# A change to a kernel

A Trainium2 kernel in raw Bass. Each change is traced through the code before it is run; then its result is given, and at the end why.

## The inputs

From the reference program:

~~~python
kernel_name = 'mk_adj_resnorm_d2_adj_r2_9432c3'
~~~

The reference program's inputs, by name, type and shape:

~~~text
x: float32 [5120, 64]
adj: float32 [5120, 5120]
L0_gnn_W_u: float32 [64, 64]
L0_gnn_diag_u: float32 [2048]
L0_gnn_par_u: float32 [2]
L0_gnn_W_i: float32 [64, 64]
L0_gnn_diag_i: float32 [3072]
L0_gnn_par_i: float32 [2]
L0_gnn_ln_gamma: float32 [64]
L0_gnn_ln_beta: float32 [64]
L1_gnn_W: float32 [64, 64]
L1_gnn_b: float32 [64]
~~~

## The kernel

This version passes the check below. Lines that stand in the diff are not repeated here, as marked.

~~~python
import concourse.bass as bass
from concourse import mybir
from contextlib import ExitStack
N = 5120
F = 64
P = 128
NB = N // P
JW = 512
JB = JW // P
NJ = N // JW
CB = 4
NQ = NB // CB
GB = 8
NG = NB // GB
RES = 2
# ... lines 16 to 35 stand in the diff
    x_rows = x.rearrange("(b p) f -> p b f", p=P)
    out_rows = out.rearrange("(b p) f -> p b f", p=P)
    adj_rows = adj.rearrange("(b p) j -> p b j", p=P)
    ctx = ExitStack()
    with ctx:
        def sb(name, shape, dt=f32):
            return ctx.enter_context(nc.sbuf_tensor(name, shape, dt))
# ... lines 43 to 91 stand in the diff
        consts_loaded = sem("consts_loaded")
        weights_loaded = sem("weights_loaded")
        slot_loaded = [sem(f"slot_loaded{i}") for i in range(NS)]
        spare_loaded = [sem(f"spare_loaded{i}") for i in range(SPARE)]
# ... lines 96 to 103 stand in the diff
        pool_chain = sem("pool_chain")
        weights_zeroed = sem("weights_zeroed")
        ident_ready = sem("ident_ready")
        fold_ready = sem("fold_ready")
        zeros_ready = sem("zeros_ready")
        ones_ready = sem("ones_ready")
        diagT_done = sem("diagT_done")
        xT_done = sem("xT_done")
        xT_ready = sem("xT_ready")
        xw_done = sem("xw_done")
        e_ready = sem("e_ready")
        z_ready = sem("z_ready")
        residual_ready = sem("residual_ready")
        t_done = sem("t_done")
# ... lines 118 to 125 stand in the diff
        h_read = sem("h_read")
        h_squared = sem("h_squared")
        h_rstd_ready = sem("h_rstd_ready")
        var_ready = sem("var_ready")
        root_ready = sem("root_ready")
        normed = sem("normed")
        x1_ready = sem("x1_ready")
        dinv_sum = sem("dinv_sum")
        dinv_root = sem("dinv_root")
        acc_done = sem("acc_done")
        oT_ready = sem("oT_ready")
        o_turned = sem("o_turned")
        o_read = sem("o_read")
        o_centred = sem("o_centred")
        o_squared = sem("o_squared")
        o_var = sem("o_var")
        o_root = sem("o_root")
        out_ready = sem("out_ready")
        dve_chain = sem("dve_chain")
        finish_chain = sem("finish_chain")
        def feat(v, n=GB):
            return v[:, :].unsqueeze(1).to_broadcast([P, n, F])
        def rows(v, n=GB, f=F):
            return v.unsqueeze(2).to_broadcast([P, n, f])
        def chunk(step, q):
            return slot[(step * NQ + q) % NS]
# ... lines 152 to 159 stand in the diff
                for m in range(RES * NQ)]
        block = ctx.enter_context(nc.Block())
        @block.sync
        def _(sp):
            def load(view, landed, q, J):
                sp.dma_start(view, adj_rows[:, q * CB:(q + 1) * CB, J * JW:(J + 1) * JW]).then_inc(landed, 16)
            for c in range(NJ * NQ):
                if c >= NS:
                    n = c - NS
                    if n % NQ == NQ - 1:
                        sp.wait_ge(t_done, n // NQ + 1)
                    else:
                        sp.wait_ge(chunk_summed, n // NQ * (NQ - 1) + n % NQ + 1)
                    sp.wait_ge(chunk_cut, c - NS + 1)
                load(slot[c % NS][:, :, :], slot_loaded[c % NS], c % NQ, (c // NQ + RES) % NJ)
# ... lines 175 to 183 stand in the diff
                    if k == 1 and q == NQ - 1:
                        sp.wait_ge(acc_done, s + 1)
                    elif k == 1:
                        sp.wait_ge(chunk_swept, m + 1)
                    else:
                        sp.wait_ge(chunk_swept, RES * (NQ - 1) + (k - 2) * RES * NQ + m + 1)
                    sp.dma_start(pair[m], adj_rows[:, m * WB:(m + 1) * WB, k * RES * JW:(k + 1) * RES * JW])\
                      .then_inc(resident(s, q)[1], 16)
        @block.gpsimd
        def _(pool):
            chain = [0]
            def link(ins):
                chain[0] += 1
                ins.then_inc(pool_chain, 1)
                pool.wait_ge(pool_chain, chain[0])
# ... lines 199 to 205 stand in the diff
            nc.gpsimd.memset(zeros[:, :], 0.0).then_inc(zeros_ready, 1)
            link(nc.gpsimd.memset(fold[:, :], 0.0))
            link(put(fold[:, :], 1.0, [[-1, F]], 0))
            put(fold[:, :], 1.0, [[-1, F]], -F).then_inc(fold_ready, 1)
            link(nc.gpsimd.memset(fold_t[:, :], 0.0))
            link(nc.gpsimd.memset(fold_t[:, F - 1:F], -1.0))
            for h in range(2):
                link(put(fold_t[:, 0:F - 1], 1.0, [[-1, F - 1]], -h * F))
                link(put(fold_t[:, F - 1:F], 0.0, [[0, 1]], -(h * F + F - 1)))
                put(fold_t[:, F:F + 1], 1.0, [[0, 1]], -(h * F + F - 1)).then_inc(fold_ready, 1)
                pool.wait_ge(fold_ready, 2 + h)
            pool.wait_ge(consts_loaded, 16 * 7)
            for g in range(NG):
                pool.wait_ge(e_ready, g + 1)
                Xg = X[:, g * GB:(g + 1) * GB, :]
                link(nc.gpsimd.tensor_scalar(Xg, Xg, 2.0, None, ALU.mult))
# ... lines 222 to 234 stand in the diff
                Yg = Y[g % 2][:, :, :]
                pool.wait_ge(h_read, g + 1)
                nc.gpsimd.tensor_tensor(SQ[:, :, :], Yg, Yg, ALU.mult).then_inc(h_squared, 1)
                pool.wait_ge(h_rstd_ready, g + 1)
                link(nc.gpsimd.tensor_tensor(Yg, Yg, rows(h_rstd[g % 2][:, :]), ALU.mult))
                link(nc.gpsimd.tensor_tensor(Yg, Yg, feat(gamma_b), ALU.mult))
                if g == 0:
                    pool.wait_ge(residual_ready, NG)
                nc.gpsimd.tensor_tensor(Yg, Yg, X[:, g * GB:(g + 1) * GB, :], ALU.add).then_inc(normed, 1)
            for g in range(NG):
                norm_h(g)
        @block.scalar
        def _(act):
            for g in range(NG):
                act.dma_start(X[:, g * GB:(g + 1) * GB, :], x_rows[:, g * GB:(g + 1) * GB, :])\
                   .then_inc(x_loaded[g], 16)
                if g == 0:
                    act.dma_start(diag[0:USERS, :], diag_u.rearrange("(b p) -> b p", p=P)).then_inc(consts_loaded, 16)
# ... lines 253 to 301 stand in the diff
            copy_xT(NG + 3)
            copy_xT(NG + 4)
            def copy_oT(J):
                if J < RES:
                    act.wait_ge(acc_done, J + 1)
                    act.wait_ge(h_turned, NG)
                else:
                    act.wait_ge(chunk_swept, RES * (NQ - 1) + J // RES * RES * NQ)
                    act.wait_ge(o_turned, J - RES + 1)
                nc.scalar.activation(turn[J % RES][:, :], bank[J % 4][:, :], ACT.Copy).then_inc(oT_ready, 1)
            def finish(J):
                par_ = J % RES
                act.wait_ge(o_centred, J + 1)
                nc.scalar.activation(Y[0][:, JB:2 * JB, :], Y[0][:, 0:JB, :], ACT.Square).then_inc(o_squared, 1)
                act.wait_ge(o_var, J + 1)
                nc.scalar.activation(std[:, 0:JB], var[:, 0:JB], ACT.Sqrt).then_inc(o_root, 1)
                act.wait_ge(out_ready, J + 1)
                act.dma_start(out_rows[:, J * JB:(J + 1) * JB, :], Y[1][:, par_ * JB:(par_ + 1) * JB, :])\
                   .then_inc(out_stored[par_], 16)
            for k in range(NJ // RES):
                for s in range(RES):
                    copy_oT(k * RES + s)
                for s in range(RES):
                    finish(k * RES + s)
            for i in range(2):
                act.wait_ge(out_stored[i], 16 * (NJ // 2))
        @block.vector
        def _(dve):
            chain = [0]
            def link(ins):
                chain[0] += 1
                ins.then_inc(dve_chain, 1)
                dve.wait_ge(dve_chain, chain[0])
            v = nc.vector
            dve.wait_ge(consts_loaded, 16 * 7)
            link(v.tensor_tensor(par2[:, 0:1], par[:, 0:1], par[:, 1:2], ALU.mult))
            link(v.tensor_tensor(par2[:, 1:2], par[:, 2:3], par[:, 3:4], ALU.mult))
            dve.wait_ge(diagT_done, 1)
            link(v.tensor_scalar(scale[:, 0:USERS], bank[5][:, 0:USERS], par2[:, 0:1], None, ALU.mult))
            link(v.tensor_scalar(scale[:, USERS:NB], bank[5][:, USERS:NB], par2[:, 1:2], None, ALU.mult))
            for g in range(NG):
                b0, b1_ = g * GB, (g + 1) * GB
                dve.wait_ge(xw_done, g + 1)
                link(v.tensor_tensor(C[:, :, :], xw_ps, rows(scale[:, b0:b1_]), ALU.mult))
                link(v.tensor_tensor(C[:, :, :], C[:, :, :], X[:, b0:b1_, :], ALU.add))
                link(v.tensor_reduce(rsum[:, :], C[:, :, :], AX, ALU.add))
                v.scalar_tensor_tensor(E[:, b0:b1_, 0:F - 1], rows(rsum[:, :], GB, F - 1), -1.0 / F,
                                       C[:, :, 0:F - 1], ALU.mult, ALU.add).then_inc(e_ready, 1)
            def copy_tT(step):
                dve.wait_ge(t_done, step + 1)
# ... lines 352 to 394 stand in the diff
            link(v.tensor_scalar(mask[:, 0:late], deg[:, NB - late:NB], 1.0, None, ALU.add))
            v.tensor_scalar(dinv[:, :], mask[:, :], 1.2e-38, None, ALU.max).then_inc(dinv_sum, 1)
            dve.wait_ge(dinv_root, 1)
            link(v.tensor_scalar(mask[:, :], mask[:, :], 0.0, None, ALU.is_gt))
            link(v.reciprocal(dinv[:, :], dinv[:, :]))
            link(v.tensor_tensor(dinv[:, :], dinv[:, :], mask[:, :], ALU.mult))
            def inverse_std(n, dst):
                v.tensor_scalar(var[:, :], rsum[:, :], 1.0 / F, EPS, ALU.mult, ALU.add).then_inc(var_ready, 1)
                dve.wait_ge(root_ready, n + 1)
                return v.reciprocal(dst, std[:, :])
            def stats_h(g, n):
                dve.wait_ge(h_turned, g + 1)
                v.tensor_copy(Y[g % 2][:, :, :], h_turn).then_inc(h_read, 1)
                if g == NG - 1:
                    make_z(0)
                dve.wait_ge(h_squared, g + 1)
                link(v.tensor_reduce(rsum[:, :], SQ[:, :, :], AX, ALU.add))
                inverse_std(n, h_rstd[g % 2][:, :]).then_inc(h_rstd_ready, 1)
            def norm_y(g, n):
                dve.wait_ge(normed, g + 1)
                Yg = Y[g % 2][:, :, :]
                link(v.tensor_reduce(rsum[:, :], Yg, AX, ALU.add))
                link(v.scalar_tensor_tensor(C[:, :, :], rows(rsum[:, :]), -1.0 / F, Yg, ALU.mult, ALU.add))
                link(v.tensor_tensor(Yg, C[:, :, :], C[:, :, :], ALU.mult))
                link(v.tensor_reduce(rsum[:, :], Yg, AX, ALU.add))
                link(inverse_std(n, rstd[:, :]))
                v.tensor_tensor(X[:, g * GB:(g + 1) * GB, :], C[:, :, :], rows(rstd[:, :]), ALU.mult)\
                 .then_inc(x1_ready, 1)
            def make_z(g):
                dve.wait_ge(xw_done, NG + g + 1)
                v.tensor_tensor(E[:, g * GB:(g + 1) * GB, :], xw_ps, rows(dinv[:, g * GB:(g + 1) * GB]),
                                ALU.mult).then_inc(z_ready, 1)
            for n, (what, g) in enumerate(NORMS):
                if what == "h":
                    stats_h(g, n)
                else:
                    norm_y(g, n)
                if (what, g) == ("y", NG - 2):
                    make_z(1)
            for g in range(2, NG):
                make_z(g)
            def finish(J):
                i = J % RES
                o, sq, r = Y[0][:, 0:JB, :], Y[0][:, JB:2 * JB, :], rstd[:, 0:JB]
                stage = Y[1][:, i * JB:(i + 1) * JB, :]
                blocks = slice(J * JB, (J + 1) * JB)
                def after(n, ins):
                    ins.then_inc(finish_chain, 1)
                    dve.wait_ge(finish_chain, J * 6 + n)
                dve.wait_ge(o_turned, J + 1)
                if J >= 1:
                    dve.wait_ge(out_ready, J)
                v.tensor_tensor(o, o_turn[i], E[:, blocks, :], ALU.add).then_inc(o_read, 1)
                dve.wait_ge(o_read, J + 1)
                after(1, v.tensor_tensor(o, o, rows(dinv[:, blocks], JB), ALU.mult))
                after(2, v.tensor_tensor(o, o, feat(bias_b, JB), ALU.add))
                after(3, v.scalar_tensor_tensor(o, o, 0.0, X[:, blocks, :], ALU.max, ALU.add))
                after(4, v.tensor_reduce(rsum[:, 0:JB], o, AX, ALU.add))
                v.scalar_tensor_tensor(o, rows(rsum[:, 0:JB], JB), -1.0 / F, o, ALU.mult, ALU.add)\
                 .then_inc(o_centred, 1)
                dve.wait_ge(o_squared, J + 1)
                after(5, v.tensor_reduce(rsum[:, 0:JB], sq, AX, ALU.add))
                v.tensor_scalar(var[:, 0:JB], rsum[:, 0:JB], 1.0 / F, EPS, ALU.mult, ALU.add).then_inc(o_var, 1)
                dve.wait_ge(o_root, J + 1)
                after(6, v.reciprocal(r, std[:, 0:JB]))
                if J >= RES:
                    dve.wait_ge(out_stored[i], J // RES * 16)
                v.tensor_tensor(stage, o, rows(r, JB), ALU.mult).then_inc(out_ready, 1)
            for J in range(NJ):
                finish(J)
        @block.tensor
        def _(pe):
            mm = nc.tensor.matmul
            pe.wait_ge(ident_ready, 1)
            pe.wait_ge(consts_loaded, 16 * 7)
            nc.tensor.transpose(bank[5][:, 0:NB], diag[:, :], ident[0:NB, 0:NB]).then_inc(diagT_done, 1)
            pe.wait_ge(weights_loaded, 16 * 6)
            def transpose_rows(g):
                for i in range(GB // 2):
                    b = g * GB + 2 * i
                    last = nc.tensor.transpose(xT_ps[:, i * P:(i + 1) * P],
                                               X[:, b:b + 2, :].rearrange("p b f -> p (b f)"), ident[:, :])
                last.then_inc(xT_done, 1)
# ... lines 478 to 484 stand in the diff
                return mm(acc[half[b % 2], :], E[:, b, :], view[:, b % CB, :], start=(b < 2), stop=(b >= NB - 2))
            def project_x(g):
                pe.wait_ge(x_loaded[g], 16)
                if g >= 1:
                    pe.wait_ge(xT_ready, g)
                transpose_rows(g)
                if g >= 1:
                    pe.wait_ge(e_ready, g)
                project(g, 0 if g * GB < USERS else 1)
            project_x(0)
            project_x(1)
            pe.wait_ge(zeros_ready, 1)
            for _ in range(WARM):
                for g in range(NG):
                    mm(bank[g][:, :], zeros[:, 0:P], zeros[:, :], start=True, stop=True)
            for g in range(NG):
                if g + 1 < NG and g > 0:
                    project_x(g + 1)
                if g == 0:
# ... lines 504 to 512 stand in the diff
                pe.wait_ge(tT_ready, step + 1)
                for jb in range(JB):
# ... lines 515 to 529 stand in the diff
                    pe.wait_ge(h_read, g)
                for k in range(CB):
# ... lines 532 to 590 stand in the diff
                transpose_rows(g)
            def project_x1(g):
                if g >= 1:
                    pe.wait_ge(z_ready, g)
                project(NG + g, 2)
            def out_sweep(s, q):
                view, landed, loads = resident(s, q)
                pe.wait_ge(landed, loads * 16)
                for b in range(q * CB, (q + 1) * CB):
                    last = sweep(bank[s], view, b)
                last.then_inc(chunk_swept if q < NQ - 1 else acc_done, 1)
            def pair_sweep(k, m):
                landed, loads = resident(m % RES, m // RES)[1:]
                pe.wait_ge(landed, (loads + k) * 16)
                for s in range(RES):
                    for b in range(m * WB, (m + 1) * WB):
                        last = mm(bank[(k * RES + s) % 4][half[b % 2], :], E[:, b, :],
                                  pair[m][:, b % WB, s * JW:(s + 1) * JW], start=(b < 2), stop=(b >= NB - 2))
                last.then_inc(chunk_swept, 1)
            def turn_o(J):
                pe.wait_ge(oT_ready, J + 1)
                if J == 0:
                    pe.wait_ge(h_read, NG)
                if J >= RES:
                    pe.wait_ge(o_read, J - RES + 1)
                for jb in range(JB):
                    last = mm(o_turn[J % RES][:, jb, :], turn[J % RES][:, jb * P:(jb + 1) * P], fold[:, :],
                              start=True, stop=True)
                last.then_inc(o_turned, 1)
            def first_round(lo, hi):
                for q in range(lo, hi):
                    pe.wait_ge(z_ready, q * CB // GB + 1)
                    for s in range(RES):
                        out_sweep(s, q)
            transpose_x1(0)
            turn_h(NG - 1)
            project_x1(0)
            transpose_x1(1)
            project_x1(1)
            transpose_x1(2)
            first_round(0, 2)
            project_x1(2)
            transpose_x1(3)
            first_round(2, 4)
            project_x1(3)
            first_round(4, 7)
            transpose_x1(4)
            first_round(7, 8)
            project_x1(4)
            first_round(8, NQ)
            for k in range(1, NJ // RES):
                if k >= 2:
                    pe.wait_ge(oT_ready, (k - 1) * RES)
                for m in range(RES * NQ):
                    pair_sweep(k, m)
                    if m == 1:
                        for s in range(RES):
                            turn_o((k - 1) * RES + s)
            for s in range(RES):
                turn_o(NJ - RES + s)
_INS = ['x', 'adj', 'L0_gnn_W_u', 'L0_gnn_diag_u', 'L0_gnn_par_u', 'L0_gnn_W_i', 'L0_gnn_diag_i',
        'L0_gnn_par_i', 'L0_gnn_ln_gamma', 'L0_gnn_ln_beta', 'L1_gnn_W', 'L1_gnn_b']
def kernel(**inputs):
    import numpy as _np
    import concourse.bacc as _bacc
    from concourse import mybir as _mybir
    from concourse.bass_utils import run_bass_kernel_spmd as _run
    nc = _bacc.Bacc("TRN2", target_bir_lowering=False, num_devices=1)
    arrays, args = {}, []
    for name in _INS:
        a = _np.ascontiguousarray(inputs[name])
        arrays[f"in_{name}_dram"] = a
        args.append(nc.dram_tensor(f"in_{name}_dram", a.shape, _mybir.dt.from_np(a.dtype), kind="ExternalInput").ap())
    args.append(nc.dram_tensor("out_dram", (N, F), _mybir.dt.float32, kind="ExternalOutput").ap())
    build(nc, *args)
    r = _run(nc, [arrays], core_ids=[0])
    return r.results[0]["out_dram"]
~~~

## The check

Each version is built for the chip and then run in the instruction-level simulator with its race detector on. The run must end, and the outputs must be finite and agree with the reference within bounds. A version can fail by a data race, a semaphore race, a deadlock, NaN or inf, wrong values, a read of memory that it has not written, or a refusal by the build. The simulator fills memory that was never written with NaN and refuses most reads of bytes that still belong to an earlier tile.

## Change 1, to the kernel above

~~~diff
--- before.py
+++ after.py
@@ -16,20 +16,20 @@
 USERS = 2048 // P
 HS = NG * JB
 Q32 = 32
-NS = 13
-NU = NG * (NJ - 1)
+NS = 9
+UNITS = 2
+UQ = 4
 SPARE = NB // CB * RES - NS
-T_UNITS = 4
-ACT_MOVES = [(1, 0), (2, 1), (3, 2), (0, 3), (2, 0), (1, 3), (3, 1)]
-DVE_MOVES = [(0, 0), (1, 1), (2, 2), (3, 3)]
-POOL_MOVES = [(0, 1), (1, 2), (2, 3), (3, 0), (0, 2)]
+T_GROUPS = 7
+ACT_MOVES = [(a, c) for a in range(4) for c in range(4) if (a + c) % 2]
+POOL_MOVES = [(a, c) for a in range(4) for c in range(4) if (a + c) % 2 == 0]
+ACT_COPIES = [(a, d) for a in range(4) for d in range(1, 4) if (a + d) % 2]
+DVE_COPIES = [(a, d) for a in range(4) for d in range(1, 4) if (a + d) % 2 == 0]
 EPS = 1e-5
 NORMS = [("h", 0)] + [v for g in range(1, NG) for v in (("h", g), ("y", g - 1))] + [("y", NG - 1)]
-ROOT_AFTER = [9, 12, 14, 16, 18, 19]
-WARM = 4
+WARM = 1
 def build(nc, x, adj, W_u, diag_u, par_u, W_i, diag_i, par_i, gamma, beta, W1, b1, out):
     f32 = mybir.dt.float32
-    bf16 = mybir.dt.bfloat16
     ALU = mybir.AluOpType
     ACT = mybir.ActivationFunctionType
     AX = mybir.AxisListType.X
@@ -43,49 +43,52 @@
         def sem(name):
             return ctx.enter_context(nc.semaphore(name))
         slot = [sb(f"slot{i}", [P, CB, JW]) for i in range(NS)]
-        cut = [sb(f"cut{i}", [P, 4, 2, JW]) for i in range(2)]
-        turned = [sb(f"turned{i}", [P, 4, 2, JW]) for i in range(2)]
+        cut = [sb(f"cut{i}", [P, 4, 2, 2, JW]) for i in range(UNITS)]
+        cut_last = sb("cut_last", [P, 4, 2, JW])
+        turned = sb("turned", [P, 4, 2, JW])
         WB = CB // RES
         X = sb("X", [P, NB, F])
         E = sb("E", [P, NB, F])
-        T = [sb(f"T{i}", [P, JB, F + 1]) for i in range(2)]
-        spare_of = [v[:, :, :, :].rearrange("p c h j -> p (c h j)") for v in (*cut, *turned)]
-        spare = [spare_of[i // 2][:, i % 2 * CB * JW:(i % 2 + 1) * CB * JW].rearrange("p (b j) -> p b j", b=CB)
-                 for i in range(SPARE)]
-        adjT = [spare_of[3][:, (2 + i) * 2 * JW:(3 + i) * 2 * JW].rearrange("p (e j) -> p e j", e=2)
-                for i in range(2)]
+        T = [sb(f"T{i}", [P, JB, 4, F]) for i in range(2)]
+        before = T[1][:, :, :, :].rearrange("p b d f -> p (b d f)")
+        after = T[0][:, :, :, :].rearrange("p b d f -> p (b d f)")
+        zeros = before[:, 0:512]
+        Wd = [before[:, 512:640], before[:, 640:768], sb("W_out", [P, P])[:, :]]
+        diag = before[0:NB, 768:768 + P]
+        Y = [after[:, i * GB * F:(i + 1) * GB * F].rearrange("p (b f) -> p b f", f=F) for i in range(2)]
+        spare_of = [(cut_last, "p c h j -> p (c h j)", 2), (cut[0], "p c h e j -> p (c h e j)", 4),
+                    (cut[1], "p c h e j -> p (c h e j)", 4), (turned, "p c h j -> p (c h j)", 2)]
+        spare = [v.rearrange(merge)[:, i * CB * JW:(i + 1) * CB * JW].rearrange("p (b j) -> p b j", b=CB)
+                 for v, merge, n in [(t[(slice(None),) * len(t.shape)], m, n) for t, m, n in spare_of] for i in range(n)]
         turn = [sb(f"turn{i}", [P, JW]) for i in range(2)]
         xT = turn[1][:, :]
-        Y = [sb(f"Y{i}", [P, GB, F]) for i in range(2)]
         C = sb("C", [P, GB, F])
         SQ = sb("SQ", [P, GB, F])
         ident = sb("ident", [P, P])
         fold = sb("fold", [P, F])
         fold_t = sb("fold_t", [P, F + 1])
-        zeros = sb("zeros", [P, 512], bf16)
-        Wd = sb("Wd", [P, 3, 2 * F])
         gamma_b = sb("gamma_b", [P, F])
         beta_b = sb("beta_b", [P, F])
         bias_b = sb("bias_b", [P, F])
         par = sb("par", [P, 4])
         par2 = sb("par2", [P, 2])
-        diag = sb("diag", [NB, P])
         scale = sb("scale", [P, NB])
         deg = sb("deg", [P, NB])
         dinv = sb("dinv", [P, NB])
-        mask = sb("mask", [P, NB])
+        mask = scale
         rsum = sb("rsum", [P, GB])
         var = sb("var", [P, GB])
         std = sb("std", [P, GB])
         rstd = sb("rstd", [P, GB])
         h_rstd = [sb(f"h_rstd{i}", [P, GB]) for i in range(2)]
-        bank = [ctx.enter_context(nc.psum_tensor(f"bank{i}", [P, 512], f32)) for i in range(8)]
+        acc = ctx.enter_context(nc.psum_tensor("acc", [P, 4, 512], f32))
+        bank = [acc[:, i, :] for i in range(4)]
+        bank += [ctx.enter_context(nc.psum_tensor(f"bank{i}", [P, 512], f32))[:, :] for i in range(4, 8)]
         half = [slice(0, F), slice(F, 2 * F)]
         t_acc = bank[5]
-        t_turn = bank[5][:, 0:JB * (F + 1)].rearrange("p (b f) -> p b f", f=F + 1)
+        t_turn = bank[6][:, 0:JB * (F + 1)].rearrange("p (b f) -> p b f", f=F + 1)
         h_turn = bank[5][:, :].rearrange("p (b f) -> p b f", f=F)
         o_turn = [bank[4 + i][:, 0:JB * F].rearrange("p (b f) -> p b f", f=F) for i in range(2)]
-        tr = [bank[6], bank[7]]
         xT_ps = bank[6]
         xw_ps = bank[7][:, :].rearrange("p (b f) -> p b f", f=F)
         x_loaded = [sem(f"x_loaded{g}") for g in range(NG)]
@@ -96,8 +99,8 @@
         chunk_summed = sem("chunk_summed")
         chunk_cut = sem("chunk_cut")
         moved_act = sem("moved_act")
-        moved_dve = sem("moved_dve")
         moved_pool = sem("moved_pool")
+        unit_used = sem("unit_used")
         turned_used = sem("turned_used")
         chunk_swept = sem("chunk_swept")
         out_stored = [sem(f"out_stored{i}") for i in range(2)]
@@ -118,8 +121,8 @@
         tT_ready = sem("tT_ready")
         t_turned = sem("t_turned")
         t_ready = sem("t_ready")
-        tr_done = sem("tr_done")
-        adjT_ready = [sem(f"adjT_ready{i}") for i in range(2)]
+        spread_act = sem("spread_act")
+        spread_dve = sem("spread_dve")
         h_done = sem("h_done")
         hT_ready = sem("hT_ready")
         h_turned = sem("h_turned")
@@ -152,8 +155,9 @@
         def loads_before(i):
             return len(range(i, NJ * NQ, NS))
         def resident(s, q):
-            if s == 0 and q < SPARE:
-                return spare[q], spare_loaded[q], 1
+            m = s * NQ + q
+            if m < SPARE:
+                return spare[m], spare_loaded[m], 1
             i = ((NJ - RES + s) * NQ + q) % NS
             return slot[i][:, :, :], slot_loaded[i], loads_before(i)
         pair = [resident(m % RES, m // RES)[0].rearrange("p b j -> p (b j)").rearrange("p (b j) -> p b j", b=WB)
@@ -175,9 +179,15 @@
                 if c == 0:
                     sp.wait_ge(weights_loaded, 16 * 6)
                     sp.wait_ge(consts_loaded, 16 * 7)
-            sp.wait_ge(turned_used, NU)
-            for q in range(SPARE):
-                load(spare[q], spare_loaded[q], q, 0)
+            for m in range(SPARE):
+                if m == 0:
+                    sp.wait_ge(moved_act, NJ * len(ACT_MOVES))
+                    sp.wait_ge(moved_pool, NJ * len(POOL_MOVES))
+                elif m in (2, 6):
+                    sp.wait_ge(h_done, 1 if m == 2 else 2)
+                elif m == 10:
+                    sp.wait_ge(h_done, 3)
+                load(spare[m], spare_loaded[m], m % NQ, m // NQ)
             for k in range(1, NJ // RES):
                 for m in range(RES * NQ):
                     s, q = m % RES, m // RES
@@ -199,7 +209,8 @@
             def put(v, value, pattern, base):
                 return nc.gpsimd.affine_select(out=v, in_=v, compare_op=ALU.not_equal, fill=value,
                                                base=base, pattern=pattern, channel_multiplier=1)
-            nc.gpsimd.memset(Wd[:, :, :], 0.0).then_inc(weights_zeroed, 1)
+            for w in Wd:
+                nc.gpsimd.memset(w, 0.0).then_inc(weights_zeroed, 1)
             link(nc.gpsimd.memset(ident[:, :], 0.0))
             put(ident[:, :], 1.0, [[-1, P]], 0).then_inc(ident_ready, 1)
             nc.gpsimd.memset(E[:, :, F - 1:F], 1.0).then_inc(ones_ready, 1)
@@ -222,13 +233,13 @@
                 nc.gpsimd.tensor_tensor(Xg, Xg, feat(beta_b), ALU.add).then_inc(residual_ready, 1)
             pool.wait_ge(residual_ready, NG)
             moves = 0
-            for u in range(NU):
-                pool.wait_ge(chunk_cut, 2 * u + 2)
-                if u >= 2:
-                    pool.wait_ge(turned_used, u - 1)
+            for step in range(NJ):
+                pool.wait_ge(chunk_cut, (step + 1) * NQ)
+                if step >= 1:
+                    pool.wait_ge(turned_used, step)
                 for a, c in POOL_MOVES:
-                    nc.gpsimd.tensor_copy(turned[u % 2][c * Q32:(c + 1) * Q32, a, :, :],
-                                          cut[u % 2][a * Q32:(a + 1) * Q32, c, :, :]).then_inc(moved_pool, 1)
+                    nc.gpsimd.tensor_copy(turned[c * Q32:(c + 1) * Q32, a, :, :],
+                                          cut_last[a * Q32:(a + 1) * Q32, c, :, :]).then_inc(moved_pool, 1)
                     moves += 1
                     pool.wait_ge(moved_pool, moves)
             def norm_h(g):
@@ -253,49 +264,61 @@
                     act.dma_start(diag[USERS:NB, :], diag_i.rearrange("(b p) -> b p", p=P)).then_inc(consts_loaded, 16)
                     act.dma_start(par[:, 0:2], par_u.unsqueeze(0).to_broadcast([P, 2])).then_inc(consts_loaded, 16)
                     act.dma_start(par[:, 2:4], par_i.unsqueeze(0).to_broadcast([P, 2])).then_inc(consts_loaded, 16)
-                    act.wait_ge(weights_zeroed, 1)
+                    act.wait_ge(weights_zeroed, 3)
                     for i, w in enumerate((W_u, W_i, W1)):
                         for r in range(2):
-                            act.dma_start(Wd[r * F:(r + 1) * F, i, r * F:(r + 1) * F], w)\
+                            act.dma_start(Wd[i][r * F:(r + 1) * F, r * F:(r + 1) * F], w)\
                                .then_inc(weights_loaded, 16)
             for v, d in ((gamma_b, gamma), (beta_b, beta), (bias_b, b1)):
                 act.dma_start(v[:, :], d.unsqueeze(0).to_broadcast([P, F])).then_inc(consts_loaded, 16)
             def copy_xT(n):
                 act.wait_ge(xT_done, n + 1)
                 nc.scalar.activation(xT, xT_ps[:, :], ACT.Copy).then_inc(xT_ready, 1)
-            def copy_adjT(e, n):
-                act.wait_ge(tr_done, n + 1)
-                nc.scalar.activation(adjT[n % 2][:, e, :], tr[e][:, :], ACT.Copy).then_inc(adjT_ready[e], 1)
+            def spread_T(step):
+                act.wait_ge(t_turned, step + 1)
+                for a, d in ACT_COPIES:
+                    c = (a + d) % 4
+                    nc.scalar.activation(T[step % 2][a * Q32:(a + 1) * Q32, :, d, :],
+                                         t_turn[c * Q32:(c + 1) * Q32, :, 0:F], ACT.Copy).then_inc(spread_act, 1)
+            def move(step):
+                act.wait_ge(chunk_cut, (step + 1) * NQ)
+                if step >= 1:
+                    act.wait_ge(turned_used, step)
+                for a, c in ACT_MOVES:
+                    nc.scalar.activation(turned[c * Q32:(c + 1) * Q32, a, :, :],
+                                         cut_last[a * Q32:(a + 1) * Q32, c, :, :], ACT.Copy).then_inc(moved_act, 1)
             for g in range(NG):
                 copy_xT(g)
-            for u in range(NU):
-                act.wait_ge(chunk_cut, 2 * u + 2)
-                if u >= 2:
-                    act.wait_ge(turned_used, u - 1)
-                for a, c in ACT_MOVES:
-                    nc.scalar.activation(turned[u % 2][c * Q32:(c + 1) * Q32, a, :, :],
-                                         cut[u % 2][a * Q32:(a + 1) * Q32, c, :, :], ACT.Copy).then_inc(moved_act, 1)
+            for step in range(NJ):
+                spread_T(step)
+                move(step)
             act.wait_ge(dinv_sum, 1)
             nc.scalar.activation(dinv[:, :], dinv[:, :], ACT.Sqrt).then_inc(dinv_root, 1)
             def root(n):
                 act.wait_ge(var_ready, n + 1)
                 nc.scalar.activation(std[:, :], var[:, :], ACT.Sqrt).then_inc(root_ready, 1)
             def copy_hT(g):
-                act.wait_ge(h_done, g + 1)
+                act.wait_ge(h_done, g // 2 + 1)
                 if g >= 2:
                     act.wait_ge(h_turned, g - 1)
-                nc.scalar.activation(turn[g % 2][:, :].rearrange("p (k a r) -> p a k r", k=CB, r=Q32),
-                                     bank[g][:, :].rearrange("p (a k r) -> p a k r", k=CB, r=Q32),
+                if g < NG - 1:
+                    sums = acc[:, :, g * P:(g + 1) * P].rearrange("p a (k r) -> p a k r", r=Q32)
+                else:
+                    sums = bank[4].rearrange("p (a k r) -> p a k r", k=CB, r=Q32)
+                nc.scalar.activation(turn[g % 2][:, :].rearrange("p (k a r) -> p a k r", k=CB, r=Q32), sums,
                                      ACT.Copy).then_inc(hT_ready, 1)
-            for n in range(HS):
-                for e in range(2):
-                    copy_adjT(e, n)
-                if n % JB == 1 and n >= JB:
-                    copy_hT(n // JB - 1)
-                if n in ROOT_AFTER:
-                    root(ROOT_AFTER.index(n))
-            copy_hT(NG - 1)
-            for g, n in enumerate(range(len(ROOT_AFTER), len(NORMS))):
+            copy_hT(0)
+            copy_hT(1)
+            root(0)
+            root(1)
+            copy_hT(2)
+            root(2)
+            copy_hT(3)
+            root(3)
+            root(4)
+            copy_hT(4)
+            root(5)
+            for g, n in enumerate(range(6, len(NORMS))):
                 root(n)
                 if g < 3:
                     copy_xT(NG + g)
@@ -352,43 +375,39 @@
                 v.tensor_copy(turn[0][:, :], t_acc[:, :]).then_inc(tT_ready, 1)
             def copy_t(step, i):
                 dve.wait_ge(t_turned, step + 1)
-                v.tensor_copy(T[i][:, :, :], t_turn).then_inc(t_ready, 1)
+                v.tensor_copy(T[i][:, :, 0, :], t_turn[:, :, 0:F]).then_inc(t_ready, 1)
                 v.tensor_copy(deg[:, step * JB:(step + 1) * JB], t_turn[:, :, F]).then_inc(t_ready, 1)
+                for a, d in DVE_COPIES:
+                    c = (a + d) % 4
+                    v.tensor_copy(T[i][a * Q32:(a + 1) * Q32, :, d, :],
+                                  t_turn[c * Q32:(c + 1) * Q32, :, 0:F]).then_inc(spread_dve, 1)
             def cut_chunk(c):
-                u, h = c // 2, c % 2
+                step, q = c // NQ, c % NQ
                 dve.wait_ge(slot_loaded[c % NS], (c // NS + 1) * 16)
-                if u >= 2 and h == 0:
-                    dve.wait_ge(moved_act, (u - 1) * len(ACT_MOVES))
-                    dve.wait_ge(moved_pool, (u - 1) * len(POOL_MOVES))
-                    dve.wait_ge(moved_dve, (u - 1) * len(DVE_MOVES))
-                v.transpose(cut[u % 2][:, :, h, :].rearrange("p c (j k r) -> p j k c r", j=JB, r=Q32),
+                if q < UNITS * UQ:
+                    u = q // UQ
+                    if step >= 1 and q % UQ == 0:
+                        dve.wait_ge(unit_used, (step - 1) * UNITS + u + 1)
+                    to = cut[u][:, :, q % 2, q % UQ // 2, :]
+                else:
+                    if step >= 1 and q == UNITS * UQ:
+                        dve.wait_ge(moved_act, step * len(ACT_MOVES))
+                        dve.wait_ge(moved_pool, step * len(POOL_MOVES))
+                    to = cut_last[:, :, q % 2, :]
+                v.transpose(to.rearrange("p c (j k r) -> p j k c r", j=JB, r=Q32),
                             slot[c % NS][:, :, :].rearrange("p k (j c r) -> p j k c r", j=JB, r=Q32))\
                  .then_inc(chunk_cut, 1)
-            def move(u):
-                dve.wait_ge(chunk_cut, 2 * u + 2)
-                if u >= 2:
-                    dve.wait_ge(turned_used, u - 1)
-                for a, c in DVE_MOVES:
-                    v.tensor_copy(turned[u % 2][c * Q32:(c + 1) * Q32, a, :, :],
-                                  cut[u % 2][a * Q32:(a + 1) * Q32, c, :, :]).then_inc(moved_dve, 1)
-            for c in range(4):
+            for c in range(NQ):
                 cut_chunk(c)
-            move(0)
             copy_tT(0)
             copy_t(0, 0)
-            for u in range(NU):
-                turn_due = u % NG == T_UNITS
-                step = u // NG + 1
-                if turn_due:
-                    copy_tT(step)
-                if u + 2 < NU:
-                    cut_chunk(2 * u + 4)
-                if turn_due:
-                    copy_t(step, step % 2)
-                if u + 2 < NU:
-                    cut_chunk(2 * u + 5)
-                if u + 1 < NU:
-                    move(u + 1)
+            for step in range(1, NJ):
+                for q in range(UQ):
+                    cut_chunk(step * NQ + q)
+                copy_tT(step)
+                copy_t(step, step % 2)
+                for q in range(UQ, NQ):
+                    cut_chunk(step * NQ + q)
             dve.wait_ge(t_ready, 2 * NJ)
             late = RES * JB
             link(v.tensor_scalar(mask[:, late:NB], deg[:, 0:NB - late], 1.0, None, ALU.add))
@@ -478,7 +497,7 @@
             def project(n, w):
                 pe.wait_ge(xT_ready, n + 1)
                 for i in range(GB // 2):
-                    last = mm(bank[7][:, i * P:(i + 1) * P], xT[:, i * P:(i + 1) * P], Wd[:, w, :],
+                    last = mm(bank[7][:, i * P:(i + 1) * P], xT[:, i * P:(i + 1) * P], Wd[w],
                               start=True, stop=True)
                 last.then_inc(xw_done, 1)
             def sweep(acc, view, b):
@@ -504,9 +523,9 @@
                     pe.wait_ge(ones_ready, 1)
                 pe.wait_ge(e_ready, g + 1)
                 for q in range(g * GB // CB, (g + 1) * GB // CB):
-                    pe.wait_ge(slot_loaded[q], 16)
+                    pe.wait_ge(slot_loaded[q % NS], (q // NS + 1) * 16)
                     for b in range(q * CB, (q + 1) * CB):
-                        last = sweep(t_acc, slot[q], b)
+                        last = sweep(t_acc, chunk(0, q), b)
                     last.then_inc(chunk_summed if q < NQ - 1 else t_done, 1)
             pe.wait_ge(fold_ready, 3)
             def turn_t(step):
@@ -515,15 +534,6 @@
                     last = mm(t_turn[:, jb, :], turn[0][:, jb * P:(jb + 1) * P], fold_t[:, :], start=True, stop=True)
                 last.then_inc(t_turned, 1)
             turn_t(0)
-            def transpose_adj(n):
-                gp, jb = n // JB, n % JB
-                for m in range(2 * CB):
-                    for e in range(2):
-                        last = nc.tensor.transpose(tr[e][:, :].rearrange("p (h a k r) -> p h k a r", h=2, k=CB, r=Q32)
-                                                   [:, m // CB, m % CB],
-                                                   chunk(NJ - 1, 2 * gp + m // CB)[half[e], m % CB, jb * P:(jb + 1) * P],
-                                                   ident[half[e], half[e]])
-                last.then_inc(tr_done, 1)
             def turn_h(g):
                 pe.wait_ge(hT_ready, g + 1)
                 if g >= 1:
@@ -532,59 +542,61 @@
                     last = nc.tensor.transpose(bank[5][:, :].rearrange("p (h k f) -> p k h f", h=2, f=F)[:, k],
                                                turn[g % 2][:, k * P:(k + 1) * P], ident[:, :])
                 last.then_inc(h_turned, 1)
+            def t_pairs(step, lo, hi):
+                for p in range(lo, hi):
+                    q = p // 2
+                    if p % 2 == 0:
+                        c = step * NQ + q
+                        pe.wait_ge(slot_loaded[c % NS], (c // NS + 1) * 16)
+                    for b in (2 * p, 2 * p + 1):
+                        last = sweep(t_acc, chunk(step, q), b)
+                    if p == HS - 1:
+                        last.then_inc(t_done, 1)
+                    elif p % 2 == 1:
+                        last.then_inc(chunk_summed, 1)
+            def h_group(step, u, jb):
+                for c in range(4):
+                    for a in range(4):
+                        rows_a = slice(a * Q32, (a + 1) * Q32)
+                        for h in range(2):
+                            last = mm(acc[half[h], a, u * 2 * P:(u + 1) * 2 * P], T[step % 2][rows_a, jb, (c - a) % 4, :],
+                                      cut[u][rows_a, c, h, :, jb * P:(jb + 1) * P],
+                                      start=False, stop=False, skip_group_check=True)
+                return last
+            def h_last(step, jb):
+                for h in range(2):
+                    last = mm(bank[4][half[h], :], T[step % 2][:, jb, 0, :], turned[:, :, h, jb * P:(jb + 1) * P],
+                              start=False, stop=False, skip_group_check=True)
+                return last
             def h_step(step):
-                pe.wait_ge(t_ready, step * 2 + 2)
-                for gp in range(NG):
-                    u = step * NG + gp
-                    if gp < T_UNITS:
-                        first, last_pair = gp * HS // T_UNITS, (gp + 1) * HS // T_UNITS
-                    else:
-                        first = last_pair = 0
-                    for jb in range(JB):
-                        for p in range(first + jb * (last_pair - first) // JB, first + (jb + 1) * (last_pair - first) // JB):
-                            q = p // 2
-                            if p % 2 == 0:
-                                c = (step + 1) * NQ + q
-                                pe.wait_ge(slot_loaded[c % NS], (c // NS + 1) * 16)
-                            for b in (2 * p, 2 * p + 1):
-                                last = sweep(t_acc, chunk(step + 1, q), b)
-                            if p == HS - 1:
-                                last.then_inc(t_done, 1)
-                            elif p % 2 == 1:
-                                last.then_inc(chunk_summed, 1)
-                        if gp == T_UNITS and jb == 1:
-                            turn_t(step + 1)
-                        if jb == 0:
-                            pe.wait_ge(moved_act, (u + 1) * len(ACT_MOVES))
-                            pe.wait_ge(moved_dve, (u + 1) * len(DVE_MOVES))
-                            pe.wait_ge(moved_pool, (u + 1) * len(POOL_MOVES))
-                        for h in range(2):
-                            last = mm(bank[gp][half[h], :], T[step % 2][:, jb, 0:F],
-                                      turned[u % 2][:, :, h, jb * P:(jb + 1) * P],
-                                      start=False, stop=False, skip_group_check=True)
-                    last.then_inc(turned_used, 1)
-            def last_h_step():
-                step = NJ - 1
-                transpose_adj(0)
-                pe.wait_ge(t_ready, step * 2 + 2)
-                for n in range(HS):
-                    gp, jb = n // JB, n % JB
-                    if n % JB == 2 and n >= JB:
-                        turn_h(gp - 1)
-                    for e in range(2):
-                        pe.wait_ge(adjT_ready[e], n + 1)
-                    if n + 1 < HS:
-                        transpose_adj(n + 1)
-                    for h in range(2):
-                        last = mm(bank[gp][half[h], :], T[step % 2][:, jb, 0:F],
-                                  adjT[n % 2][:, :, h * JW // 2:(h + 1) * JW // 2],
-                                  start=False, stop=False, skip_group_check=True)
+                final = step == NJ - 1
+                for n in range(UNITS * JB):
+                    u, jb = n // JB, n % JB
+                    if not final and n < T_GROUPS:
+                        t_pairs(step + 1, n * HS // T_GROUPS, (n + 1) * HS // T_GROUPS)
+                    if n == 0:
+                        pe.wait_ge(t_ready, step * 2 + 2)
+                        pe.wait_ge(spread_act, (step + 1) * len(ACT_COPIES))
+                        pe.wait_ge(spread_dve, (step + 1) * len(DVE_COPIES))
+                    if jb == 0:
+                        pe.wait_ge(chunk_cut, step * NQ + (u + 1) * UQ)
+                    if final and u == 1 and jb % 2 == 1:
+                        turn_h(jb // 2)
+                    last = h_group(step, u, jb)
                     if jb == JB - 1:
-                        last.then_inc(h_done, 1)
+                        last.then_inc(unit_used if not final else h_done, 1)
+                if not final:
+                    turn_t(step + 1)
+                pe.wait_ge(moved_act, (step + 1) * len(ACT_MOVES))
+                pe.wait_ge(moved_pool, (step + 1) * len(POOL_MOVES))
+                for jb in range(JB):
+                    last = h_last(step, jb)
+                last.then_inc(turned_used if not final else h_done, 1)
             pe.wait_ge(xT_ready, NG)
-            for step in range(NJ - 1):
+            for step in range(NJ):
                 h_step(step)
-            last_h_step()
+            turn_h(2)
+            turn_h(3)
             def transpose_x1(g):
                 pe.wait_ge(x1_ready, g + 1)
                 pe.wait_ge(xT_ready, NG + g)
~~~

### Trace

1. Hunks in order.
- Constants: NS 13→9, UNITS=2, UQ=4, SPARE=11, T_GROUPS=7, 8 ACT and 8 Pool moves, 6 + 6 copy pairs, WARM=1.
- Buffers: larger `cut`, new `cut_last`, one `turned`, 4-way `T`. `zeros`, `Wd[0:2]` and `diag` live in T[1], `Y` lives in T[0], and `mask = scale`.
- PSUM: banks 0-3 become `acc`; `t_turn` moves to bank 6.
- Semaphores: `moved_dve`, `tr_done`, `adjT_ready` go; `unit_used`, `spread_act`, `spread_dve` come.
- SP: spares gated by moves and `h_done`.
- Pool: three memsets, moves per step.
- ACT: `spread_T`, `move`, a new `copy_hT` source and root order.
- DVE: `copy_t` with spreads, new cut targets.
- PE: `t_pairs`, `h_group`, `h_last`, new `h_step`.

2. Does it fit? Bytes per partition: slots 73728, cut 65536, cut_last and turned 32768, X and E 20480, T 8192, W_out 512, turn 4096, C and SQ 4096, ident/fold/fold_t 1028, gamma/beta/bias 768, par and par2 24, scale/deg/dinv 480, small statistics 192. The sum is 211900 against about 212,800. The old layout sums to 212628, so the new one is smaller.

3. Do the aliases die in time? T[1] holds zeros at 0:512, weights at 512:768 and diag at 768:896. The first new writes are `copy_t(1, 1)` and ACT's `spread_T(1)`, both after `t_turned` 2, which PE posts after the warm matmuls and all `project_x` calls. `weights_zeroed` reaches 3, and ACT waits 3. T[0] is last read in step 8. `Y` is first written after `h_turned` 1, posted in step 9, where T[1] is read. `mask` is written after the last read of `scale`. All three are ordered.

4. Is the arithmetic right? The transpose puts column c*32+r of row block a on partition a*32+r. `h_group` reads T slice `(c - a) % 4`, and the spreads fill slice d from `c = (a + d) % 4`; d=0 is the direct copy. The 6 + 6 pairs cover a=0..3, d=1..3. Chunk q goes to half q%2, e=(q%4)//2, so group 2u+e sits at columns g*128, which `copy_hT` reads. q=8,9 go through cut_last and turned to bank 4. The values agree. The warm matmuls write zero with start=True to banks 0-4, so later start=False sums begin from zero with bits set.

5. Are row tiles safe? In `h_group`, `acc[half[h], a, ...]` is written only from rows a*32, so there each of banks 0-3 has one row tile. The output is 64 x 256 fp32, inside one bank. Start 96 for K=32 is a listed row position.

6. Do the ring and the steps stall? Chunk 9 needs chunk 0 summed and cut; both are early. In a middle step s=4, `h_step(3)` interleaves pairs 0-10 by n=3, needing chunks 40-45, freed by chunks up to 36. DVE has cut those. `unit_used` 7 then lets DVE cut chunk 40, which frees chunk 49's slot. n=6 sums to pair 19, posting t_done 5, and `copy_tT(4)` follows. `turn_t(4)` precedes `h_last(3)`, whose moves need chunk_cut 40, already reached. In the last step no t_pairs run. No cycle appears.

7. Are T and bank 6 reused safely? `turn_t(step+1)` follows PE's waits for t_ready and both spread counts of `step`. T[i] is rewritten two steps later, after PE has passed `h_last(step-2)`. Overlapping bytes are ordered.

8. Are the spares right? m=0,1 fill cut_last after 80 and 80 moves; m=2-5 cut[0] after h_done 1; m=6-9 cut[1] after 2; m=10 turned after 3. Residents s=1, q=1..9 map to (90+q)%9, the slots of chunks 91-99. Load counts follow `loads_before`. These close.

9. Does the tail order stall? ACT runs copies 0,1, roots 0,1, copy 2, root 2, copy 3, roots 3,4, copy 4, root 5. Root 1 needs turn_h(1), issued at u=1, jb=3, needing hT_ready 2 and h_read 1. Root 3 needs turn_h(2) after h_last, whose moves ended earlier. Root 5 needs turn_h(3). Nothing circular.

10. Who touches banks 0-3 at the end? In step 9, u=0, jb=3 posts h_done 1 by `last.then_inc(unit_used if not final else h_done, 1)`. ACT's `copy_hT(0)` waits `act.wait_ge(h_done, g // 2 + 1)`, that is 1, and reads `acc[:, :, 0:128]`, all four banks and all partitions. PE goes on to n=4, u=1, jb=0. `turn_h` is called only when `jb % 2 == 1`, so no hT_ready wait precedes this group. If chunk_cut has reached 98, it writes `acc[half[h], a, 256:512]` in the same four banks. Columns are disjoint, but bank and quadrants coincide.
The PSUM page of the Trainium skill names a TensorE write beside a ScalarE read of one bank and quadrant as a collision even at disjoint columns. The first wait, turn_h(0) at jb=1, comes after 32 matmuls. Does something delay ACT? It must finish move(9), whose chunk_cut 100 may come later, and the `dinv` Sqrt behind `dinv_sum`, so timing may shift the overlap; nothing orders it. `copy_hT(1)` also reads these banks while jb=1 and jb=2 groups can write, since PE asks for hT_ready 2 only at jb=3.

11. Who reads bank 6? ACT's `spread_T` and DVE's `copy_t` both wait only `t_turned >= step + 1`. DVE reads all partitions of `t_turn`, ACT reads quadrants c of it. No semaphore joins the two before their reads, in any of ten steps. The PSUM page of the Trainium skill counts read against read on one bank and quadrant as a collision. ACT may lag behind move(step-1) in some steps, but for step 0 it is free once copy_xT(4) is done, so both start at the same increment.

12. Weighing. Space, aliases, arithmetic, ring and tail close. Two unordered PSUM bank sharings stay open: ACT against DVE on bank 6 at every step, met first, and ACT reads against PE writes on banks 0-3 in the last step. The forecast is a bank conflict; the doubt is whether the detector counts disjoint bytes and paired reads, since every overlapping byte is ordered.

Verdict before the run: it fails with a data race (chance of passing: 42 in 100).

### Result

The version failed with a data race.

~~~text
PsumBankConflict: PSUM bank conflict (core 0): Activation READ(bank6) and the earlier DVE READ(bank6) both use PSUM bank 6, partitions 32-63, and nothing orders them: the earlier instruction is DVE instruction #37 and engine Activation is only synchronized with DVE instructions through #35.
Prior Instruction I-1212 : DVE TensorCopy out=[dt.float32@deg_set:[[40, 128], [1, 4]]] in=[dt.float32@bank6_set+64:[[512, 128], [65, 4]]]  update:S[t_ready]++1
Current Instruction I-831 : ACT Activation wait:S[t_turned]>=1 out=[dt.float32@T0_set+64:[[1024, 32], [256, 4], [1, 64]]] in=[dt.float32@bank6_set+16384:[[512, 32], [65, 4], [1, 64]], 0, 1, 0] func=ActivationFunctionType.Copy  update:S[spread_act]++1
~~~

## Trying a fix

Step 11 found this. DVE instruction #37, I-1212, is the `deg` copy of step 0, posting `t_ready`. I-831 is the first `spread_T` copy, waiting only `t_turned` 1 and reading bank 6, partitions 32-63; ACT knows DVE through #35, `copy_tT(0)`. A wait for DVE's spreads must order them; step 10's banks 0-3 need one too.

~~~diff
--- before.py
+++ after.py
@@ -277,4 +277,5 @@
             def spread_T(step):
                 act.wait_ge(t_turned, step + 1)
+                act.wait_ge(spread_dve, (step + 1) * len(DVE_COPIES))
                 for a, d in ACT_COPIES:
                     c = (a + d) % 4
@@ -581,4 +582,6 @@
                     if jb == 0:
                         pe.wait_ge(chunk_cut, step * NQ + (u + 1) * UQ)
+                    if final and n == JB:
+                        pe.wait_ge(hT_ready, 2)
                     if final and u == 1 and jb % 2 == 1:
                         turn_h(jb // 2)
~~~

DVE's sixth spread follows its other bank 6 reads, so ACT starts after all of them; `copy_t` waits for nothing from the same step's `spread_T`. In the last step `hT_ready` 2 needs `h_done` 1, moves, cuts and the `dinv` Sqrt behind `dinv_sum`, and nothing that depends on unit 1, so neither wait closes a cycle. No space is added. The remaining risk is a fault past step 0, in the row-tiled sums or the tail, that the early stop hid. Chance of passing: 80 in 100.

The patched version passed the check.

The pass confirms the bank 6 repair; no run tested the `hT_ready` wait alone, though by the printed lines it holds back unit 1's writes until both copies have read. The patched version was not run on a chip. The patch cures both conflicts. It gives up the overlap of ACT's spreads with DVE's, and of unit 1 with ACT's last moves. "must order them" is too strong: DVE waiting for ACT, or a second copy of the turned sums in another bank for one of the two readers, would also do; moving `t_turn` as a whole to another bank would not.

## Why change 1 failed

The deciding rule, on the PSUM page of the Trainium skill, is that two engines may not use one bank and quadrant unordered, reads included. Before the change `t_turn` lay in bank 5 and was read by DVE alone, and each `copy_hT` read its own bank while PE wrote the next. A chip is exposed too: that page measured ScalarE and VectorE reads colliding, with mostly wrong data.

The trace in hindsight. Step 11 decided it. Step 12's doubt is settled for reads: the detector counts disjoint bytes too, since the degree copy reads column 64 of each 65-column group and ACT reads columns 0-63.

Step 2 is false in "The old layout sums to 212628": the old buffers add up to 212604. The new sum, 211900, holds.

Step 10's second conflict, ACT reading banks 0-3 while PE writes other columns, was not reached by the failing run. The code supports it: `copy_hT(0)` and `copy_hT(1)` wait for `h_done` 1, and unit 1 could start before they had read. The patched version puts the two reads first, with PE waiting for `hT_ready` 2 before unit 1; `copy_hT(2)` and `copy_hT(3)` already waited for `h_done` 2, after the last of those writes. No run shows the ACT read against the PE write.

To carry over. When a change gives a second engine part of a PSUM evacuation, check every pair of engines on each bank and quadrant, read against read included; waiting on the same producer semaphore does not order the two readers.
